# A change to a kernel

A Trainium2 kernel in raw Bass. Each change is traced through the code before it is run; then its result is given, and at the end why.

## The inputs

From the reference program:

~~~python
kernel_name = 'mk_gnn_resnorm_d4_gnn_r8_9f2984'
~~~

The reference program's inputs, by name, type and shape:

~~~text
x: float32 [6250, 64]
src: int32 [200000]
dst: int32 [200000]
edge_attr_16: float32 [200000, 16]
edge_attr_64: float32 [200000, 64]
edge_weight1: float32 [200000, 1]
L0_gnn_u: float32 [1, 64]
L0_gnn_W1: float32 [64, 256]
L0_gnn_b1: float32 [256]
L0_gnn_W2: float32 [256, 64]
L0_gnn_b2: float32 [64]
L1_gnn_u: float32 [16, 1]
L1_gnn_W1: float32 [257, 128]
L1_gnn_b1: float32 [128]
L1_gnn_W2: float32 [128, 64]
L1_gnn_b2: float32 [64]
L1_gnn_gamma: float32 [64]
L1_gnn_beta: float32 [64]
L2_gnn_W1: float32 [128, 64]
L2_gnn_b1: float32 [64]
L2_gnn_W2: float32 [64, 64]
L2_gnn_b2: float32 [64]
L2_gnn_Wg: float32 [64, 64]
L2_gnn_bg: float32 [64]
L3_gnn_W_l: float32 [64, 64]
L3_gnn_b_l: float32 [64]
L3_gnn_W_r: float32 [64, 64]
L3_gnn_b_r: float32 [64]
L3_gnn_W_e: float32 [16, 64]
L3_gnn_att: float32 [4, 16]
L3_gnn_bias: float32 [64]
L3_gnn_gamma: float32 [64]
L3_gnn_beta: float32 [64]
~~~

## The kernel

This version passes the check below. Parts that the changes do not touch are left out, as marked.

~~~python
import itertools
import numpy as np
import concourse.bass as bass
from concourse import mybir
from contextlib import ExitStack
F32 = mybir.dt.float32
I32 = mybir.dt.int32
BF16 = mybir.dt.bfloat16
ALU = mybir.AluOpType
ACT = mybir.ActivationFunctionType
AX = mybir.AxisListType
ds = bass.ds
P = 128
N = 6250
E = 200000
D = 64
H = E // 2
NJ = -(-N // P)
NP = P * NJ
FULLP, LASTJ = N // NJ, N % NJ
W = 512
C = 4
# ... lines 23 to 28 left out
SR, SC = 64, E // 64
KR, KC, KT = 1600, 125, 40
# ... lines 31 to 33 left out
HEADS, HC, ED = 4, 16, 16
# ... lines 35 to 49 left out
    def __init__(self, it, base, unroll=UNROLL):
        self.it, self.base, self.unroll = it, base, unroll
# ... lines 52 to 63 left out
        for lag, step in steps:
# ... lines 65 to 80 left out
def each_group(eng, *steps):
    run_ticks(eng, 0, NG + 1 + max(lag for lag, _ in steps), steps)
def wait_from(eng, sem, value):
    if not isinstance(value, int) or value > 0:
        eng.wait_ge(sem, value)
# ... lines 86 to 90 left out
def both_halves(table, row, width):
    rows = table.rearrange("(h r) f -> r h f", h=2)[ds(row, width), :, :]
    return rows.rearrange("(p c) h f -> p h c f", c=C)
# ... lines 94 to 102 left out
def turn_to_features(nc, bank, by_edges, g, ident, q=P):
    for cc in range(C):
        mm = nc.tensor.transpose(bank[0:q, cc * P:cc * P + g.p], by_edges[0:g.p, cc, :, :].rearrange("p h f -> p (h f)"), ident[0:g.p, 0:g.p])
    return mm
def turn_in_order(nc, bank, by_edges, g, ident):
    for cc in range(C):
        mm = nc.tensor.transpose(by_place(bank, g)[:, :, cc], by_edges[0:g.p, cc, :, :].rearrange("p h f -> p (h f)"), ident[0:g.p, 0:g.p])
    return mm
def turn_to_edges(nc, bank, t, g, ident):
    for cc in range(C):
        mm = nc.tensor.transpose(bank[0:g.p, cc, :], by_place(t, g)[:, :, cc], ident[:, :])
    return mm
def build(nc, x, src, dst, ea16, ea64, ew, w0a, b0a, w0b, b0b, u1, w1a, b1a, w1b, b1b, g1, be1,
          w2a, b2a, w2b, b2b, w2g, b2g, wl, bl, wr, br, we, att, bias3, g3, be3, out):
    ctx = ExitStack()
    with ctx:
        def dram(name, shape, dt):
            return nc.dram_tensor(name, shape, dt, kind="Internal").ap()
        t1 = dram("t1", [E, 2 * D], F32)
        t2 = dram("t2", [E, D], F32)
        t3 = dram("t3", [E, T3], F32)
        start2 = dram("start2", [E, D], F32)
        start3 = dram("start3", [E, D], F32)
        wsum = dram("wsum", [E, 1], F32)
        srcs = dram("srcs", [E, 1], I32)
        dsts = dram("dsts", [E, 1], I32)
# ... lines 129 to 134 stand in the diff
        def ps(c, name, shape, dt=F32):
            return c.enter_context(nc.psum_tensor(f"{name}_{next(serial)}", shape, dt))
        def sem(c, name):
            c.sems.append(nc.alloc_semaphore(f"{name}_{next(serial)}"))
            return c.sems[-1]
        X = sb(ctx, "X", [P, NJ, D])
        ident = sb(ctx, "ident", [P, P])
        nid = sb(ctx, "nid", [P, NJ])
# ... lines 143 to 145 left out
        prime = sb(ctx, "prime", [P, 1])
        ix3, ix4 = (sb(ctx, n, [P, NG + 1, 2, C], I32) for n in ("ix3", "ix4"))
        order = [{k: sb(ctx, f"{k}{o}", [P, NJ], dt) for k, dt in
                  (("first", I32), ("last", I32), ("span", F32), ("cnt", F32))} for o in range(2)]
        with Stage(nc) as c:
            si, di = (sb(c, n, [P, SF], I32) for n in ("si", "di"))
            flip = sb(c, "flip", [P, LOGN - ROW + 1])
            ends = Ends(nc, sb, ps, sem, c, 0, dst, order[0], nid, rowlast)
            ends_1 = Ends(nc, sb, ps, sem, c, 1, srcs, order[1], nid, rowlast, ends)
            blank = Blank(nc, sb, sem, c, start2)
            with Stage(nc) as cc:
                setup(nc, sb, ps, sem, x, src, dst, X, ident, nid, valid, sel2, si, di, flip,
                      Marks(nc, sb, ps, sem, cc, 0, dst, marks, ident, ew, wsum), ends)
# ... lines 159 to 168 stand in the diff
    cut = FULLP // 16 * 16
    for a, b in ((0, cut), (cut, FULLP)):
        yield slice(a, b), NJ, flat[a * NJ:b * NJ, :].rearrange("(p j) f -> p j f", j=NJ)
    yield slice(FULLP, FULLP + 1), LASTJ, flat[FULLP * NJ:N, :].rearrange("(p j) f -> p j f", j=LASTJ)
ROW = LOGN - 7
def network():
    for k in range(1, LOGN + 1):
# ... lines 176 to 192 left out
def setup(nc, sb, ps, sem, x, src, dst, X, ident, nid, valid, sel2, si, di, flip, marks, ends):
    with Stage(nc) as c:
        nodei = sb(c, "nodei", [P, NJ], I32)
        parti = sb(c, "parti", [P, 1], I32)
        bits = sb(c, "bits", [P, LOGN - ROW + 2], I32)
# ... lines 198 to 201 left out
        with nc.Block() as block:
            @block.sync
            def _(sp):
# ... lines 205 to 208 left out
                for t, k in ((si, src), (di, dst)):
                    for part, rows in sort_rows(k):
                        sp.dma_start(t[part, 0:rows.shape[1]], rows).then_inc(pairs_in, 16)
                sp.wait_ge(cleared, 3)
                for s, j, rows in node_rows(x):
                    sp.dma_start(X[s, 0:j, :], rows).then_inc(nodes_in, 16)
# ... lines 215 to 218 left out
            def _(pool):
                nc.gpsimd.memset(zerop[:, :], 0.0).then_inc(made, 1)
                nc.gpsimd.memset(ones2[:, :], 1.0).then_inc(made, 1)
                nc.gpsimd.iota(nodei[:, :], pattern=[[1, NJ]], base=0, channel_multiplier=NJ).then_inc(made, 1)
                nc.gpsimd.iota(parti[:, :], pattern=[[0, 1]], base=0, channel_multiplier=1).then_inc(made, 1)
                pool.wait_ge(made, 4)
                nc.gpsimd.affine_select(out=ident[:, :], in_=zerop[:, :], compare_op=ALU.not_equal, fill=1.0, base=0,
                                        pattern=[[-1, P]], channel_multiplier=1).then_inc(made, 1)
                nc.gpsimd.affine_select(out=sel2g[:, :], in_=ones2[:, :], compare_op=ALU.is_ge, fill=0.0, base=0,
                                        pattern=[[1, P]], channel_multiplier=-D).then_inc(made, 1)
                pool.wait_ge(made, 6)
                nc.gpsimd.affine_select(out=sel2f[:, :], in_=sel2g[:, :], compare_op=ALU.is_ge, fill=0.0, base=D - 1,
                                        pattern=[[-1, P]], channel_multiplier=D).then_inc(made, 1)
            @block.vector
            def _(dve):
# ... lines 234 to 242 left out
                for k in range(ROW, LOGN):
                    at = k - ROW + 1
# ... lines 245 to 259 left out
    cut = full // 16 * 16
# ... lines 261 to 273 left out
def sort_and_edge_sums(nc, sb, ps, sem, si, di, flip, srcs, dsts, ends, ends_1, marks_1, blank, indices, ea64, marks, t1, wsum, wn, ident, sel2):
# ... lines 275 to 280 left out
    with Stage(nc) as c:
# ... lines 282 to 287 left out
        rows = [sb(c, f"rows{i}", [P, 2, C, 2, D]) for i in range(2)]
# ... lines 289 to 294 left out
        stored = [sem(c, f"stored{i}") for i in range(2)]
        turned, spread, feats, summed, maxed, rowed, drained = (
# ... lines 297 to 473 left out
class Marks:
    def __init__(self, nc, sb, ps, sem, c, o, key, marks, ident, ew=None, wsum=None):
        self.nc, self.o, self.flat, self.marks, self.ident, self.ew, self.wsum = nc, o, key.rearrange("e o -> (e o)"), marks, ident, ew, wsum
        self.edge = sb(c, "edge", [SR, SC + 1], I32)
        self.mark = sb(c, "mark", [SR, SC])
# ... lines 479 to 489 left out
    def load(self, sp):
        rows = self.flat.rearrange("(p f) -> p f", f=SC)
        sp.dma_start(self.edge[:, 1:SC + 1], rows).then_inc(self.edges_in, 16)
        with self.nc.allow_non_contiguous_dma(reason="one key of each row"):
# ... lines 494 to 538 left out
class Ends:
    def __init__(self, nc, sb, ps, sem, c, o, key, info, nid, rowlast, lent=None):
        self.nc, self.key, self.info, self.nid, self.rowlast = nc, key, info, nid, rowlast[o]
# ... lines 542 to 549 left out
        self.below1, self.below2, self.below3, self.row, self.upto, self.before = (
            sb(c, n, [P, NJ]) for n in ("below1", "below2", "below3", "row", "upto", "before"))
# ... lines 552 to 559 left out
        with self.nc.allow_non_contiguous_dma(reason="the last key of each block"):
# ... lines 561 to 569 left out
    def fetch_rows(self, pool):
# ... lines 571 to 574 left out
        for j in range(NJ):
            nc.gpsimd.indirect_dma_start(self.rows1[:, j, :], None, self.rowlast, bass.IndirectOffsetOnAxis(ap=self.index1[:, j:j + 1], axis=0),
                                         bounds_check=KT - 1, oob_is_err=False).then_inc(self.rows_in, 16)
    def fetch_keys(self, pool):
        nc = self.nc
        pool.wait_ge(self.v, 7)
        for j in range(NJ):
            nc.gpsimd.indirect_dma_start(self.rows2[:, j, :], None, self.key.rearrange("(r s) o -> r (s o)", s=KC),
                                         bass.IndirectOffsetOnAxis(ap=self.index2[:, j:j + 1], axis=0),
                                         bounds_check=KR - 1, oob_is_err=False).then_inc(self.keys_in, 16)
        pool.wait_ge(self.v, 12)
        with nc.allow_non_contiguous_dma(reason="one count of each partition"):
# ... lines 587 to 589 left out
    def link(self, dve, n, ins):
        ins.then_inc(self.v, 1)
        dve.wait_ge(self.v, n)
# ... lines 593 to 603 left out
        self.link(dve, 6, nc.vector.scalar_tensor_tensor(out=self.row[:, :], in0=self.below1[:, :], scalar=float(KT), in1=self.below2[:, :],
                                                         op0=ALU.mult, op1=ALU.add))
# ... lines 606 to 611 left out
        self.link(dve, 10, nc.vector.scalar_tensor_tensor(out=self.upto[:, :], in0=self.row[:, :], scalar=float(KC), in1=self.below3[:, :],
                                                          op0=ALU.mult, op1=ALU.add))
        self.link(dve, 11, nc.vector.tensor_copy(self.before[:, 1:NJ], self.upto[:, 0:NJ - 1]))
        self.link(dve, 12, nc.vector.memset(self.before[0:1, 0:1], 0.0))
    def finish(self, dve):
        nc, info = self.nc, self.info
# ... lines 618 to 632 left out
UNITS = [(4 * u, min(4, NJ - 4 * u)) for u in range(-(-NJ // 4))]
# ... lines 634 to 639 left out
def column_of(vector):
    return vector.rearrange("(p o) -> p o", o=1)
def norm(nc, sb, sem, ahead, t, o, behind):
    with Stage(nc) as c:
        s_sum, s_mean, s_sq, s_var, s_sd, s_rs = (sb(c, n, [P, NJ]) for n in ("s_sum", "s_mean", "s_sq", "s_var", "s_sd", "s_rs"))
        chain, root = sem(c, "chain"), sem(c, "root")
        with nc.Block() as block:
            @block.vector
            def _(dve):
                count = [0]
                def link(ins):
                    count[0] += 1
                    ins.then_inc(chain, 1)
                    dve.wait_ge(chain, count[0])
                for f in ahead:
                    link(f(nc.vector))
                link(nc.vector.tensor_reduce(s_sum[:, :], t[:, :, :], AX.X, ALU.add))
                link(nc.vector.tensor_scalar(s_mean[:, :], s_sum[:, :], 1.0 / D, None, ALU.mult))
                link(nc.vector.tensor_tensor(o[:, :, :], t[:, :, :], per_node(s_mean), ALU.subtract))
                link(nc.vector.tensor_tensor(t[:, :, :], o[:, :, :], o[:, :, :], ALU.mult))
                link(nc.vector.tensor_reduce(s_sq[:, :], t[:, :, :], AX.X, ALU.add))
                link(nc.vector.tensor_scalar(s_var[:, :], s_sq[:, :], 1.0 / D, EPS, ALU.mult, ALU.add))
                dve.wait_ge(root, 1)
                link(nc.vector.reciprocal(s_rs[:, :], s_sd[:, :]))
                link(nc.vector.tensor_tensor(o[:, :, :], o[:, :, :], per_node(s_rs), ALU.mult))
# ... lines 665 to 667 left out
            def _(act):
                act.wait_ge(chain, len(ahead) + 6)
# ... lines 670 to 680 left out
        for k in range(a, b):
            sp.dma_start(self.flat[:, k * self.width:(k + 1) * self.width], self.zeros[:, :]).then_inc(self.filled, 16)
    def wait(self, eng):
        eng.wait_ge(self.filled, 16 * 100)
def gather_rows(pool, nc, dest, width, table, index, counted):
    for j in range(NJ):
        nc.gpsimd.indirect_dma_start(dest[:, j, :], None, table, bass.IndirectOffsetOnAxis(ap=index[:, j:j + 1], axis=0),
# ... lines 688 to 729 stand in the diff
                if 0 <= t - lag < NU:
# ... lines 731 to 740 stand in the diff
            @block.sync
            def _(sp):
                sp.dma_start(carry[:, :], source[H - 1:H, :].to_broadcast((P, width))).then_inc(small_in, 16)
                sp.dma_start(keyi[:, :], key[H:H + 1, :].to_broadcast((P, 1))).then_inc(small_in, 16)
                if mlp:
                    sp.dma_start(W1[:, :], w0a).then_inc(weights_in, 16)
                    sp.dma_start(W2[:, :, :], w0b.rearrange("(q p) f -> p q f", q=2)).then_inc(weights_in, 16)
                    with nc.allow_non_contiguous_dma(reason="biases by partition"):
                        sp.dma_start(B1[:, :], b0a.rearrange("(q p) -> p q", q=2)).then_inc(weights_in, 16)
# ... lines 750 to 757 stand in the diff
                    sp.dma_start(V2[:, :], w1b).then_inc(weights_in, 16)
                    sp.dma_start(GA[:, :], row_of(g1)).then_inc(weights_in, 16)
                    sp.dma_start(BE[:, :], row_of(be1)).then_inc(weights_in, 16)
                for h, w in enumerate(weights):
                    sp.dma_start(WW[:, h * D:(h + 1) * D], w).then_inc(small_in, 16)
                    if biases:
                        sp.dma_start(BIAS[:, h * D:(h + 1) * D], row_of(biases[h])).then_inc(small_in, 16)
# ... lines 765 to 774 stand in the diff
                        nc.gpsimd.indirect_dma_start(G[:, j, :], None, source, bass.IndirectOffsetOnAxis(ap=info["last"][:, j:j + 1], axis=0),
                                                     bounds_check=E - 1, oob_is_err=False).then_inc(rows_in[u], 16)
                for u, (a, k) in enumerate(UNITS):
                    pool.wait_ge(rowed, u + 1)
# ... lines 779 to 784 stand in the diff
                    n, (a, k) = turn_no[kind, u], UNITS[u]
                    wait_from(pe, copies, n - 1)
                    for j in range(k):
                        mm = nc.tensor.transpose(p_turn[n % 2][0:rows_of, j * P:(j + 1) * P], columns(j), ident[:, :])
                    mm.then_inc(turns, 1)
                def table_rows(u):
                    a, k = UNITS[u]
                    pe.wait_ge(copies, turn_no["z", u] + 1)
                    wait_from(pe, rowed, u)
                    for j in range(k):
                        mm = nc.tensor.matmul(p_tab[:, j, :], fz[u % 2][:, j * P:(j + 1) * P], WW[:, :], start=True, stop=True)
                    mm.then_inc(tabbed, 1)
                def hidden_1(u):
                    n, (a, k) = hid_no["g", u], UNITS[u]
                    pe.wait_ge(copies, turn_no["x", u] + 1)
                    wait_from(pe, acts, n - 1)
                    nc.tensor.matmul(p_hid[n % 2][:, 0:k * P], V1a[:, :], fa[u % 2][:, 0:k * P], start=True, stop=False)
                    nc.tensor.matmul(p_hid[n % 2][:, 0:k * P], V1b[:, :], fx[u % 2][:, 0:k * P], start=False, stop=True).then_inc(hids, 1)
                def hidden_0(u):
                    a, k = UNITS[u]
                    pe.wait_ge(copies, turn_no["0", u] + 1)
                    for q in range(2):
                        n = hid_no[str(q), u]
# ... lines 808 to 829 stand in the diff
                    turn("a", u, lambda j: G[:, a + j, :], P)
                    pe.wait_ge(x1s, u + 1)
                    turn("x", u, lambda j: XM[:, a + j, :], P)
                def turn_0(u):
                    pe.wait_ge(z0s, u + 1)
                    turn("0", u, lambda j: z0[u % 2][:, j, :], D)
                def turn_z(u):
# ... lines 837 to 858 stand in the diff
                    n, (a, k) = turn_no[kind, u], UNITS[u]
                    act.wait_ge(turns, n + 1)
                    nc.scalar.activation(to[0:rows_of, 0:k * P], p_turn[n % 2][0:rows_of, 0:k * P], ACT.Copy).then_inc(copies, 1)
                def to_rows(u):
                    a, k = UNITS[u]
                    act.wait_ge(tabbed, u + 1)
                    nc.scalar.activation(rows[:, a:a + k, :], p_tab[:, 0:k, :], ACT.Copy).then_inc(rowed, 1)
# ... lines 866 to 890 stand in the diff
                    copy("x", u, fx[u % 2], P)
                def copy_0(u):
                    wait_from(act, hids, hid_no["1", u - 2] + 1 if u > 1 else 0)
                    copy("0", u, f0[u % 2], D)
                def copy_z(u):
                    wait_from(act, tabbed, u - 1)
                    copy("z", u, fz[u % 2], D)
                def square_0(u):
                    k = UNITS[u][1]
                    act.wait_ge(ys, u + 1)
                    wait_from(act, v0s, u - 1)
                    nc.scalar.activation(sq0[u % 2][:, 0:k, :], yc[u % 2][:, 0:k, :], ACT.Square, scale=0.125).then_inc(q0s, 1)
                def square_2(u):
                    k = UNITS[u][1]
                    act.wait_ge(zs, u + 1)
                    wait_from(act, v2s, u - 1)
                    nc.scalar.activation(sq2[u % 2][:, 0:k, :], zc[u % 2][:, 0:k, :], ACT.Square, scale=0.125).then_inc(q2s, 1)
                def root_0(u):
                    a, k = UNITS[u]
                    act.wait_ge(v0s, u + 1)
                    nc.scalar.activation(s_sd[:, a:a + k], s_var[:, a:a + k], ACT.Sqrt, bias=eps[:, 0:1]).then_inc(d0s, 1)
                def root_1(u):
                    a, k = UNITS[u]
                    act.wait_ge(v1s, u + 1)
                    nc.scalar.activation(s_sd[:, a:a + k], s_var[:, a:a + k], ACT.Sqrt, bias=eps[:, 0:1]).then_inc(d1s, 1)
                def root_2(u):
                    a, k = UNITS[u]
                    act.wait_ge(v2s, u + 1)
                    nc.scalar.activation(s_sd[:, a:a + k], s_var[:, a:a + k], ACT.Sqrt, bias=eps[:, 0:1]).then_inc(d2s, 1)
                if mlp:
                    act.wait_ge(weights_in, 16 * 14)
# ... lines 922 to 934 stand in the diff
                def link(ins):
                    count[0] += 1
                    ins.then_inc(chain, 1)
                    dve.wait_ge(chain, count[0])
                def mark(ins):
                    count[0] += 1
                    ins.then_inc(chain, 1)
                def mean_of(t, a, k):
                    link(nc.vector.tensor_reduce(s_sum[:, a:a + k], t[:, 0:k, :], AX.X, ALU.add))
                    link(nc.vector.tensor_scalar(s_mean[:, a:a + k], s_sum[:, a:a + k], 1.0 / D, None, ALU.mult))
                def inverse(a, k):
                    link(nc.vector.reciprocal(s_rs[:, a:a + k], s_sd[:, a:a + k]))
                def spread_0(u):
                    a, k = UNITS[u]
                    dve.wait_ge(q0s, u + 1)
                    nc.vector.tensor_reduce(s_var[:, a:a + k], sq0[u % 2][:, 0:k, :], AX.X, ALU.add).then_inc(v0s, 1)
                def spread_1(u):
                    a, k = UNITS[u]
                    dve.wait_ge(q1s, u + 1)
                    nc.vector.tensor_reduce(s_var[:, a:a + k], sq1[u % 2][:, 0:k, :], AX.X, ALU.add).then_inc(v1s, 1)
                def spread_2(u):
                    a, k = UNITS[u]
                    dve.wait_ge(q2s, u + 1)
                    nc.vector.tensor_reduce(s_var[:, a:a + k], sq2[u % 2][:, 0:k, :], AX.X, ALU.add).then_inc(v2s, 1)
                def z_0(u):
# ... lines 960 to 971 stand in the diff
                    a, k = UNITS[u]
                    dve.wait_ge(ys, u + 1)
                    dve.wait_ge(d0s, u + 1)
                    inverse(a, k)
                    nc.vector.tensor_tensor(XM[:, a:a + k, 0:D], yc[u % 2][:, 0:k, :], bn(s_rs[:, a:a + k], k), ALU.mult).then_inc(x1s, 1)
                def combine(u):
                    a, k = UNITS[u]
                    dve.wait_ge(rows_in[u], 16 * k)
                    mark(nc.vector.tensor_tensor(G[:, a:a + k, 0:D], G[:, a:a + k, 0:D], SC[:, a:a + k, :], ALU.add))
                    link(nc.vector.tensor_tensor(G[:, a:a + k, D:2 * D], G[:, a:a + k, D:2 * D], MC[:, a:a + k, :], ALU.max))
                    nc.vector.tensor_tensor(XM[:, a:a + k, D:2 * D], G[:, a:a + k, 0:D], bn(per[:, a:a + k], k), ALU.mult).then_inc(ms, 1)
                def centre_1(u):
                    a, k = UNITS[u]
                    dve.wait_ge(d1s, u + 1)
                    dve.wait_ge(x1s, u + 1)
# ... lines 987 to 994 stand in the diff
                                                        op0=ALU.mult, op1=ALU.add))
                    mean_of(z[u % 2], a, k)
                    nc.vector.tensor_tensor(zc[u % 2][:, 0:k, :], z[u % 2][:, 0:k, :], bn(s_mean[:, a:a + k], k), ALU.subtract).then_inc(zs, 1)
                def pooled(u):
                    a, k = UNITS[u]
                    dve.wait_ge(rows_in[u], 16 * k)
                    wait_from(dve, q2s, u - 1)
                    wait_from(dve, xs, u - 1)
                    link(nc.vector.tensor_tensor(G[:, a:a + k, :], G[:, a:a + k, :], SC[:, a:a + k, :], ALU.add))
                    link(nc.vector.tensor_tensor(G[:, a:a + k, :], G[:, a:a + k, :], bn(per[:, a:a + k], k), ALU.mult))
                    link(nc.vector.tensor_tensor(z[u % 2][:, 0:k, :], G[:, a:a + k, :], X[:, a:a + k, :], ALU.add))
                    mean_of(z[u % 2], a, k)
                    nc.vector.tensor_tensor(zc[u % 2][:, 0:k, :], z[u % 2][:, 0:k, :], bn(s_mean[:, a:a + k], k), ALU.subtract).then_inc(zs, 1)
                def scale_2(u):
                    a, k = UNITS[u]
                    dve.wait_ge(zs, u + 1)
                    dve.wait_ge(d2s, u + 1)
                    inverse(a, k)
                    nc.vector.tensor_tensor(X[:, a:a + k, :], zc[u % 2][:, 0:k, :], bn(s_rs[:, a:a + k], k), ALU.mult).then_inc(xs, 1)
                def biased_rows(u):
                    a, k = UNITS[u]
                    dve.wait_ge(tabbed, u + 1)
                    nc.vector.tensor_tensor(rows[:, a:a + k, :], p_tab[:, 0:k, :], BIAS[:, :].unsqueeze(1).to_broadcast((P, k, 2 * D)), ALU.add).then_inc(rowed, 1)
# ... lines 1018 to 1024 stand in the diff
                    link(nc.vector.tensor_tensor(safe[:, :], iszero[:, :], w, ALU.add))
                    link(nc.vector.reciprocal(inv[:, :], safe[:, :]))
                    link(nc.vector.tensor_tensor(quot[:, :], w, inv[:, :], ALU.mult))
                    link(nc.vector.scalar_tensor_tensor(out=factor[:, :], in0=quot[:, :], scalar=1.0, in1=nz[:, :], op0=ALU.add, op1=ALU.mult))
# ... lines 1029 to 1055 stand in the diff
                        due(t, (FEW + 1, spread_2), (FEW + 5, biased_rows), (FEW + 2, scale_2), (FEW, pooled))
def edges_3(nc, sb, ps, sem, ix, marks, tabg, start, prime, next_start, t2, ident, b2a, w2b, b2b, w2g, b2g):
    MARKS, LAGS, ROUND = 8, 5, 8
    with Stage(nc) as c:
        zeros = sb(c, "zeros", [P, 2, C * D])
        blank, blanked = sem(c, "blank"), sem(c, "blanked")
        W2, WG, W2T, WF = (sb(c, n, [P, P]) for n in ("W2", "WG", "W2T", "WF"))
        B1, B2, BG, BF = (sb(c, n, [P, 1]) for n in ("B1", "B2", "BG", "BF"))
# ... lines 1064 to 1067 left out
        rows = [sb(c, f"rows{i}", [P, 2, C, D]) for i in range(2)]
        p_gate = ps(c, "p_gate", [P, C * P])
        p_first, p_got, p_inter = ([ps(c, f"{n}{i}", [P, C * P]) for i in range(2)] for n in ("p_first", "p_got", "p_inter"))
        p_out = ps(c, "p_out", [P, C, P])
        zeroed, weights_in, folds, folded = (sem(c, n) for n in ("zeroed", "weights_in", "folds", "folded"))
        first_in, got_in = ([sem(c, f"{n}{i}") for i in range(AHEAD)] for n in ("first_in", "got_in"))
        mk_in = [sem(c, f"mk_in{i}") for i in range(MARKS)]
        stored = [sem(c, f"stored{i}") for i in range(2)]
        (turned_first, turned_got, owned, added, relued, mixed, scored, gates, products, summed, rowed, drained) = (
            sem(c, n) for n in ("turned_first", "turned_got", "owned", "added", "relued", "mixed",
                                "scored", "gates", "products", "summed", "rowed", "drained"))
        def each(eng, *steps):
            run_ticks(eng, 0, NG + 1 + max(lag for lag, _ in steps), steps, MARKS + LAGS, ROUND)
        with nc.Block() as block:
            @block.sync
            def _(sp):
                sp.wait_ge(zeroed, 2)
                for h in range(2):
                    at = slice(h * D, (h + 1) * D)
                    for t, w in ((W2, w2b), (WG, w2g)):
                        sp.dma_start(t[at, at], w).then_inc(weights_in, 16)
                    with nc.allow_non_contiguous_dma(reason="biases by partition"):
                        for t, b in ((B1, b2a), (B2, b2b), (BG, b2g)):
                            sp.dma_start(t[at, :], column_of(b)).then_inc(weights_in, 16)
                def load(g):
                    s, m, row = g.slot(AHEAD), g.slot(MARKS), snapped(sp, g.row)
                    wait_from(sp, summed, g.n - MARKS + 1)
                    for h in range(2):
                        at = slice(h * D, (h + 1) * D)
                        sp.dma_start(mk[m][at, 0:g.w], marks[1][h, 0:1, ds(row, g.w)].to_broadcast((D, g.w))).then_inc(mk_in[m], 16)
# ... lines 1098 to 1147 left out
            def _(act):
# ... lines 1149 to 1154 left out
                def to_rows(g):
# ... lines 1156 to 1209 left out
def edges_4(nc, sb, ps, sem, ix, ea16, marks, tabg, start, prime, t3, ident, sel2, we, att):
    R = 2 * HEADS
    with Stage(nc) as c:
# ... lines 1213 to 1225 left out
        rows = [sb(c, f"rows{i}", [P, 2, C, T3]) for i in range(2)]
# ... lines 1227 to 1229 left out
        zeroed, made, weights_in = (sem(c, n) for n in ("zeroed", "made", "weights_in"))
        first_in, got_in, mk_in = ([sem(c, f"{n}{i}") for i in range(AHEAD)] for n in ("first_in", "got_in", "mk_in"))
        stored = [sem(c, f"stored{i}") for i in range(2)]
# ... lines 1233 to 1237 left out
        with nc.Block() as block:
# ... lines 1239 to 1256 left out
            def _(pool):
# ... lines 1258 to 1260 left out
                nc.gpsimd.affine_select(out=second[:, :], in_=onesr[:, :], compare_op=ALU.is_equal, fill=0.0, base=-1,
                                        pattern=[[-HC, R]], channel_multiplier=1).then_inc(made, 1)
# ... lines 1263 to 1435 left out
        rows = sb(c, "rows", [P, NJ, T3])
# ... lines 1437 to 1445 left out
        cleared, rows_in, small_in, chain, fed, exped, totals, rooted = (
            sem(c, n) for n in ("cleared", "rows_in", "small_in", "chain", "fed", "exped", "totals", "rooted"))
# ... lines 1448 to 1460 left out
                def link(ins):
                    count[0] += 1
                    ins.then_inc(chain, 1)
                    dve.wait_ge(chain, count[0])
# ... lines 1465 to 1563 left out
~~~

## The check

Each version is built for the chip and then run in the instruction-level simulator with its race detector on. The run must end, and the outputs must be finite and agree with the reference within bounds. A version can fail by a data race, a semaphore race, a deadlock, NaN or inf, wrong values, a read of memory that it has not written, or a refusal by the build. The simulator fills memory that was never written with NaN and refuses most reads of bytes that still belong to an earlier tile.

## Change 1, to the kernel above

~~~diff
--- before.py
+++ after.py
@@ -129,6 +129,7 @@
         rowlast = [dram(f"rowlast{o}", [KT, KT], I32) for o in range(2)]
         marks = dram("marks", [2, 2, 2, H], BF16)
         tabg = [dram(f"tabg{i}", [NP, D], F32) for i in range(2)]
+        tabo = [dram(f"tabo{i}", [NP, D], F32) for i in range(2)]
         serial = itertools.count()
         def sb(c, name, shape, dt=F32):
             return c.enter_context(nc.sbuf_tensor(f"{name}_{next(serial)}", shape, dt))
@@ -159,10 +160,10 @@
             marks_1 = Marks(nc, sb, ps, sem, c, 1, srcs, marks, ident)
             sort_and_edge_sums(nc, sb, ps, sem, si, di, flip, srcs, dsts, ends, ends_1, marks_1, blank, ((dsts, ix3), (src, ix4)),
                                ea64, marks, t1, wsum, wn, ident, sel2)
-        node_chain(nc, sb, ps, sem, X, order[0], order[1], srcs, nid, ident, prime, t1, (w2a[D:2 * D, :], w2a[0:D, :]), None, tabg[0], start2,
+        node_chain(nc, sb, ps, sem, X, order[0], order[1], srcs, nid, ident, prime, t1, (w2a[D:2 * D, :], w2a[0:D, :]), None, tabg[0], tabo[0], start2,
                    (wn, w0a, b0a, w0b, b0b, u1, w1a, b1a, w1b, b1b, g1, be1))
         edges_3(nc, sb, ps, sem, ix3, marks, tabg[0], start2, prime, start3, t2, ident, b2a, w2b, b2b, w2g, b2g)
-        node_chain(nc, sb, ps, sem, X, order[1], order[0], dst, nid, ident, prime, t2, (wl, wr), (bl, br), tabg[1], start3)
+        node_chain(nc, sb, ps, sem, X, order[1], order[0], dst, nid, ident, prime, t2, (wl, wr), (bl, br), tabg[1], tabo[1], start3)
         edges_4(nc, sb, ps, sem, ix4, ea16, marks, tabg[1], start3, prime, t3, ident, sel2, we, att)
         finish_4(nc, sb, ps, sem, X, order[0], t3, valid, bias3, g3, be3, out)
 def node_rows(flat):
@@ -688,42 +689,40 @@
                                      bounds_check=E - 1, oob_is_err=False).then_inc(counted, 16)
 def bn(t, k, width=D):
     return t.unsqueeze(2).to_broadcast((P, k, width))
-def node_chain(nc, sb, ps, sem, X, info, info_next, key, nid, ident, prime, source, weights, biases, tabg, start, mlp=None):
+def node_chain(nc, sb, ps, sem, X, info, info_next, key, nid, ident, prime, source, weights, biases, tabg, tabo, start, mlp=None):
     width = 2 * D if mlp else D
-    FEW = 11 if mlp else 0
+    FEW = 13 if mlp else 0
     NU = len(UNITS)
     with Stage(nc) as c:
         G, rows = sb(c, "G", [P, NJ, width]), sb(c, "rows", [P, NJ, 2 * D])
         carry, SC = sb(c, "carry", [P, width]), sb(c, "SC", [P, NJ, D])
         WW, BIAS = sb(c, "WW", [D, 2 * D]), sb(c, "BIAS", [P, 2 * D])
-        keyi, keyf, oh = sb(c, "keyi", [P, 1], I32), sb(c, "keyf", [P, 1]), sb(c, "oh", [P, NJ])
+        keyi, feature, at, place = (sb(c, n, [P, 1], I32) for n in ("keyi", "feature", "at", "place"))
         atleast, per, eps = sb(c, "atleast", [P, NJ]), sb(c, "per", [P, NJ]), sb(c, "eps", [P, 1])
         s_sum, s_mean, s_var, s_sd, s_rs = (sb(c, n, [P, NJ]) for n in ("s_sum", "s_mean", "s_var", "s_sd", "s_rs"))
         z, zc, sq2 = ([sb(c, f"{n}{i}", [P, 4, D]) for i in range(2)] for n in ("z", "zc", "sq2"))
         fz = [sb(c, f"fz{i}", [D, 4 * P]) for i in range(2)]
         p_turn, p_hid = ([ps(c, f"{n}{i}", [P, 4 * P]) for i in range(2)] for n in ("p_turn", "p_hid"))
-        p_o0, p_o1 = ps(c, "p_o0", [P, 4, D]), ps(c, "p_o1", [P, 2, 4, D])
-        p_tab, p_prime = ps(c, "p_tab", [P, 4, 2 * D]), ps(c, "p_prime", [P, 1])
+        p_tab, p_y0, p_y1 = ps(c, "p_tab", [P, 4, 2 * D]), ps(c, "p_y0", [P, 4, D]), [ps(c, f"p_y1{i}", [P, 4, D]) for i in range(2)]
         cleared, small_in, weights_in, chain, ready = (sem(c, n) for n in ("cleared", "small_in", "weights_in", "chain", "ready"))
         rows_in = [sem(c, f"rows_in{u}") for u in range(NU)]
         turns, copies, hids, acts = (sem(c, n) for n in ("turns", "copies", "hids", "acts"))
-        zs, q2s, v2s, d2s, xs, tabbed, rowed, primed, firsts, stored = (
-            sem(c, n) for n in ("zs", "q2s", "v2s", "d2s", "xs", "tabbed", "rowed", "primed", "firsts", "stored"))
+        zs, q2s, v2s, d2s, xs, tabbed, rowed, placed, primed, firsts, stored = (
+            sem(c, n) for n in ("zs", "q2s", "v2s", "d2s", "xs", "tabbed", "rowed", "placed", "primed", "firsts", "stored"))
         if mlp:
             wn, w0a, b0a, w0b, b0b, u1, w1a, b1a, w1b, b1b, g1, be1 = mlp
             MC, XM = sb(c, "MC", [P, NJ, D]), sb(c, "XM", [P, NJ, 2 * D])
             GA, BE = sb(c, "GA", [P, D]), sb(c, "BE", [P, D])
-            W1, W2, B1, b2row = sb(c, "W1", [D, 2 * P]), sb(c, "W2", [P, 2, D]), sb(c, "B1", [P, 2]), sb(c, "b2row", [1, D])
-            V1a, V1b, V2, c2row = sb(c, "V1a", [P, P]), sb(c, "V1b", [P, P]), sb(c, "V2", [P, D]), sb(c, "c2row", [1, D])
+            W1, W2, B1, B2 = sb(c, "W1", [D, 2 * P]), sb(c, "W2", [P, 2, D]), sb(c, "B1", [P, 2]), sb(c, "B2", [D, 1])
+            V1a, V1b, V2, C2 = sb(c, "V1a", [P, P]), sb(c, "V1b", [P, P]), sb(c, "V2", [P, D]), sb(c, "C2", [D, 1])
             VU, UB, C1, C1B = (sb(c, n, [P, 1]) for n in ("VU", "UB", "C1", "C1B"))
-            V2C, v2m, c2m = sb(c, "V2C", [P, D]), sb(c, "v2m", [P, 2]), sb(c, "c2m", [1, 2])
-            ones1, b2four, c2four = sb(c, "ones1", [1, P]), sb(c, "b2four", [1, 4, D]), sb(c, "c2four", [1, 4, D])
+            V2C, v2m, C2C, even = sb(c, "V2C", [P, D]), sb(c, "v2m", [P, 2]), sb(c, "C2C", [D, 1]), sb(c, "even", [D, D])
             nz, iszero, safe, inv, quot, factor, reset = (sb(c, n, [P, NJ]) for n in ("nz", "iszero", "safe", "inv", "quot", "factor", "reset"))
-            z0, r0, y, yc, sq0, sq1, v = ([sb(c, f"{n}{i}", [P, 4, D]) for i in range(2)] for n in ("z0", "r0", "y", "yc", "sq0", "sq1", "v"))
-            f0 = [sb(c, f"f0{i}", [D, 4 * P]) for i in range(2)]
+            z0, y, yc, sq0, sq1, v = ([sb(c, f"{n}{i}", [P, 4, D]) for i in range(2)] for n in ("z0", "y", "yc", "sq0", "sq1", "v"))
+            f0, r0, r1 = ([sb(c, f"{n}{i}", [D, 4 * P]) for i in range(2)] for n in ("f0", "r0", "r1"))
             h0, h1, fa, fx, hg = ([sb(c, f"{n}{i}", [P, 4 * P]) for i in range(2)] for n in ("h0", "h1", "fa", "fx", "hg"))
-            z0s, o0s, r0s, ys, q0s, v0s, d0s, x1s, ms, o1s, o1_free, q1s, v1s, d1s = (
-                sem(c, n) for n in ("z0s", "o0s", "r0s", "ys", "q0s", "v0s", "d0s", "x1s", "ms", "o1s", "o1_free", "q1s", "v1s", "d1s"))
+            z0s, y0s, y1s, ys, q0s, v0s, d0s, x1s, ms, meant, y0_free, y1_free, q1s, v1s, d1s = (
+                sem(c, n) for n in ("z0s", "y0s", "y1s", "ys", "q0s", "v0s", "d0s", "x1s", "ms", "meant", "y0_free", "y1_free", "q1s", "v1s", "d1s"))
         TICKS = range(NU + FEW + 7)
         def due(t, *steps):
             for lag, step in steps:
@@ -731,10 +730,10 @@
                     step(t - lag)
         turn_no, hid_no = {}, {}
         for t in TICKS:
-            for kind, lag in (("a", 7), ("x", 7), ("0", 1), ("z", FEW + 3)):
+            for kind, lag in (("a", 8), ("x", 8), ("0", 1), ("z", FEW + 3)):
                 if 0 <= t - lag < NU and (mlp or kind == "z"):
                     turn_no[kind, t - lag] = len(turn_no)
-            for kind, lag in (("g", 8), ("0", 2), ("1", 2)):
+            for kind, lag in (("p", 10), ("g", 9), ("o", 3), ("0", 2), ("1", 2)):
                 if 0 <= t - lag < NU and mlp:
                     hid_no[kind, t - lag] = len(hid_no)
         with nc.Block() as block:
@@ -750,8 +749,9 @@
                         sp.dma_start(C1[:, :], column_of(b1a)).then_inc(weights_in, 16)
                         sp.dma_start(VU[:, :], w1a[4 * D:4 * D + 1, :].rearrange("o f -> f o")).then_inc(weights_in, 16)
                     sp.dma_start(UB[:, :], u1[0:1, 0:1].to_broadcast((P, 1))).then_inc(weights_in, 16)
-                    sp.dma_start(b2row[:, :], b0b.rearrange("(o f) -> o f", o=1)).then_inc(weights_in, 16)
-                    sp.dma_start(c2row[:, :], b1b.rearrange("(o f) -> o f", o=1)).then_inc(weights_in, 16)
+                    with nc.allow_non_contiguous_dma(reason="biases by partition"):
+                        sp.dma_start(B2[:, :], column_of(b0b)).then_inc(weights_in, 16)
+                        sp.dma_start(C2[:, :], column_of(b1b)).then_inc(weights_in, 16)
                     sp.dma_start(V1a[:, :], w1a[D:3 * D, :]).then_inc(weights_in, 16)
                     sp.dma_start(V1b[0:D, :], w1a[0:D, :]).then_inc(weights_in, 16)
                     sp.dma_start(V1b[D:P, :], w1a[3 * D:4 * D, :]).then_inc(weights_in, 16)
@@ -765,10 +765,12 @@
                 for u, (a, k) in enumerate(UNITS):
                     sp.wait_ge(rowed, u + 1)
                     sp.dma_start(tabg.rearrange("(p j) f -> p j f", j=NJ)[:, a:a + k, :], rows[:, a:a + k, 0:D]).then_inc(stored, 16)
-                sp.wait_ge(stored, 16 * NU)
+                    sp.dma_start(tabo.rearrange("(p j) f -> p j f", j=NJ)[:, a:a + k, :], rows[:, a:a + k, D:2 * D]).then_inc(stored, 16)
+                sp.wait_ge(primed, 16)
                 sp.wait_ge(firsts, 16 * NJ)
             @block.gpsimd
             def _(pool):
+                nc.gpsimd.iota(feature[:, :], pattern=[[0, 1]], base=0, channel_multiplier=1).then_inc(placed, 1)
                 pool.wait_ge(cleared, 1)
                 for u, (a, k) in enumerate(UNITS):
                     for j in range(a, a + k):
@@ -779,6 +781,10 @@
                     for j in range(a, a + k):
                         nc.gpsimd.indirect_dma_start(start, bass.IndirectOffsetOnAxis(ap=info_next["first"][:, j:j + 1], axis=0), rows[:, j, D:2 * D], None,
                                                      bounds_check=E - 1, oob_is_err=False).then_inc(firsts, 16)
+                pool.wait_ge(placed, 4)
+                pool.wait_ge(stored, 32 * NU)
+                nc.gpsimd.indirect_dma_start(prime[:, :], None, tabo.rearrange("r f -> (r f)").rearrange("(n o) -> n o", o=1),
+                                             bass.IndirectOffsetOnAxis(ap=place[:, 0:1], axis=0), bounds_check=NP * D - 1, oob_is_err=False).then_inc(primed, 16)
             @block.tensor
             def _(pe):
                 def turn(kind, u, columns, rows_of):
@@ -808,22 +814,30 @@
                         wait_from(pe, acts, n - 1)
                         nc.tensor.matmul(p_hid[n % 2][:, 0:k * P], W1[:, q * P:(q + 1) * P], f0[u % 2][:, 0:k * P], start=True, stop=True).then_inc(hids, 1)
                 def out_1(u):
-                    a, k = UNITS[u]
+                    n, (a, k) = hid_no["p", u], UNITS[u]
                     pe.wait_ge(acts, hid_no["g", u] + 1)
-                    wait_from(pe, o1_free, u - 1)
-                    nc.tensor.matmul(p_o1[:, u % 2, 0:k, :], ones1[:, :], c2four[:, 0:k, :], start=True, stop=False)
+                    wait_from(pe, acts, n - 1)
+                    nc.tensor.matmul(p_hid[n % 2][0:D, 0:k * P], V2C[:, :], hg[u % 2][:, 0:k * P], start=True, stop=True).then_inc(hids, 1)
+                def out_0(u):
+                    n, (a, k) = hid_no["o", u], UNITS[u]
+                    pe.wait_ge(acts, hid_no["1", u] + 1)
+                    wait_from(pe, acts, n - 1)
+                    nc.tensor.matmul(p_hid[n % 2][0:D, 0:k * P], W2[:, 0, :], h0[u % 2][:, 0:k * P], start=True, stop=False)
+                    nc.tensor.matmul(p_hid[n % 2][0:D, 0:k * P], W2[:, 1, :], h1[u % 2][:, 0:k * P], start=False, stop=True).then_inc(hids, 1)
+                def nodes_0(u):
+                    a, k = UNITS[u]
+                    pe.wait_ge(acts, hid_no["o", u] + 1)
+                    wait_from(pe, y0_free, u)
                     for j in range(k):
-                        mm = nc.tensor.matmul(p_o1[:, u % 2, j, :], hg[u % 2][:, j * P:(j + 1) * P], V2C[:, :], start=False, stop=j == k - 1)
-                    mm.then_inc(o1s, 1)
-                def out_0(u):
-                    a, k = UNITS[u]
-                    pe.wait_ge(acts, hid_no["1", u] + 1)
-                    wait_from(pe, r0s, u)
-                    nc.tensor.matmul(p_o0[:, 0:k, :], ones1[:, :], b2four[:, 0:k, :], start=True, stop=False)
+                        mm = nc.tensor.transpose(p_y0[:, j, :], r0[u % 2][:, j * P:(j + 1) * P], ident[0:D, 0:D])
+                    mm.then_inc(y0s, 1)
+                def nodes_1(u):
+                    a, k = UNITS[u]
+                    pe.wait_ge(acts, hid_no["p", u] + 1)
+                    wait_from(pe, y1_free, u - 1)
                     for j in range(k):
-                        nc.tensor.matmul(p_o0[:, j, :], h0[u % 2][:, j * P:(j + 1) * P], W2[:, 0, :], start=False, stop=False)
-                        mm = nc.tensor.matmul(p_o0[:, j, :], h1[u % 2][:, j * P:(j + 1) * P], W2[:, 1, :], start=False, stop=j == k - 1)
-                    mm.then_inc(o0s, 1)
+                        mm = nc.tensor.transpose(p_y1[u % 2][:, j, :], r1[u % 2][:, j * P:(j + 1) * P], ident[0:D, 0:D])
+                    mm.then_inc(y1s, 1)
                 def turn_sums(u):
                     a = UNITS[u][0]
                     pe.wait_ge(ms, u + 1)
@@ -837,22 +851,18 @@
                     a = UNITS[u][0]
                     pe.wait_ge(xs, u + 1)
                     turn("z", u, lambda j: X[:, a + j, :], D)
-                def prime_rows(u):
-                    a, k = UNITS[u]
-                    pe.wait_ge(rowed, u + 1)
-                    for j in range(a, a + k):
-                        mm = nc.tensor.matmul(p_prime[:, :], rows[:, j, :], oh[:, j:j + 1], start=j == 0, stop=j == NJ - 1)
-                    mm.then_inc(primed, 1)
                 pe.wait_ge(small_in, 64 + 32 * bool(biases))
-                pe.wait_ge(ready, 3 if mlp else 1)
                 if mlp:
                     pe.wait_ge(weights_in, 16 * 14)
+                    pe.wait_ge(chain, 2)
+                    nc.tensor.matmul(p_y0[0:D, 0, 0:1], even[:, :], C2[:, :], start=True, stop=True).then_inc(meant, 1)
+                    pe.wait_ge(ready, 3)
                 for t in TICKS:
                     if mlp:
-                        due(t, (FEW + 4, table_rows), (8, hidden_1), (2, hidden_0), (9, out_1), (3, out_0), (7, turn_sums), (1, turn_0),
-                            (FEW + 3, turn_z), (FEW + 6, prime_rows))
+                        due(t, (FEW + 4, table_rows), (10, out_1), (9, hidden_1), (3, out_0), (2, hidden_0), (4, nodes_0), (11, nodes_1),
+                            (8, turn_sums), (1, turn_0), (FEW + 3, turn_z))
                     else:
-                        due(t, (FEW + 4, table_rows), (FEW + 3, turn_z), (FEW + 6, prime_rows))
+                        due(t, (FEW + 4, table_rows), (FEW + 3, turn_z))
             @block.scalar
             def _(act):
                 def copy(kind, u, to, rows_of):
@@ -866,25 +876,30 @@
                 def gelu(u):
                     n, (a, k) = hid_no["g", u], UNITS[u]
                     act.wait_ge(hids, n + 1)
-                    wait_from(act, o1s, u - 1)
+                    wait_from(act, hids, hid_no["p", u - 2] + 1 if u > 1 else 0)
                     nc.scalar.activation(hg[u % 2][:, 0:k * P], p_hid[n % 2][:, 0:k * P], ACT.Gelu, bias=C1B[:, 0:1]).then_inc(acts, 1)
                 def relus(u):
                     a, k = UNITS[u]
-                    wait_from(act, o0s, u - 1)
+                    wait_from(act, hids, hid_no["o", u - 2] + 1 if u > 1 else 0)
                     for q, h in enumerate((h0, h1)):
                         n = hid_no[str(q), u]
                         act.wait_ge(hids, n + 1)
                         nc.scalar.activation(h[u % 2][:, 0:k * P], p_hid[n % 2][:, 0:k * P], ACT.Relu, bias=B1[:, q:q + 1]).then_inc(acts, 1)
                 def square_1(u):
                     k = UNITS[u][1]
-                    act.wait_ge(o1s, u + 1)
+                    act.wait_ge(y1s, u + 1)
                     wait_from(act, v1s, u - 1)
-                    nc.scalar.activation(sq1[u % 2][:, 0:k, :], p_o1[:, u % 2, 0:k, :], ACT.Square, scale=0.125).then_inc(q1s, 1)
+                    nc.scalar.activation(sq1[u % 2][:, 0:k, :], p_y1[u % 2][:, 0:k, :], ACT.Square, scale=0.125).then_inc(q1s, 1)
                 def relu_0(u):
-                    k = UNITS[u][1]
-                    act.wait_ge(o0s, u + 1)
-                    wait_from(act, ys, u - 1)
-                    nc.scalar.activation(r0[u % 2][:, 0:k, :], p_o0[:, 0:k, :], ACT.Relu).then_inc(r0s, 1)
+                    n, (a, k) = hid_no["o", u], UNITS[u]
+                    act.wait_ge(hids, n + 1)
+                    wait_from(act, y0s, u - 1)
+                    nc.scalar.activation(r0[u % 2][:, 0:k * P], p_hid[n % 2][0:D, 0:k * P], ACT.Relu, bias=B2[:, 0:1]).then_inc(acts, 1)
+                def bias_1(u):
+                    n, (a, k) = hid_no["p", u], UNITS[u]
+                    act.wait_ge(hids, n + 1)
+                    wait_from(act, y1s, u - 1)
+                    nc.scalar.activation(r1[u % 2][:, 0:k * P], p_hid[n % 2][0:D, 0:k * P], ACT.Identity, bias=C2C[:, 0:1]).then_inc(acts, 1)
                 def copy_sums(u):
                     wait_from(act, hids, hid_no["g", u - 2] + 1 if u > 1 else 0)
                     copy("a", u, fa[u % 2], P)
@@ -922,13 +937,10 @@
                     act.wait_ge(ready, 3)
                 for t in TICKS:
                     if mlp:
-                        due(t, (8, gelu), (2, relus), (3, relu_0), (9, square_1), (7, copy_sums), (1, copy_0), (FEW + 4, to_rows), (FEW + 3, copy_z),
-                            (5, root_0), (10, root_1), (FEW + 1, root_2), (4, square_0), (FEW, square_2))
+                        due(t, (10, bias_1), (9, gelu), (3, relu_0), (2, relus), (11, square_1), (8, copy_sums), (1, copy_0), (FEW + 4, to_rows), (FEW + 3, copy_z),
+                            (6, root_0), (12, root_1), (FEW + 1, root_2), (5, square_0), (FEW, square_2))
                     else:
                         due(t, (FEW + 1, root_2), (FEW + 3, copy_z), (FEW, square_2))
-                act.wait_ge(primed, NU)
-                nc.scalar.activation(prime[:, :], p_prime[:, :], ACT.Copy).then_inc(ready, 1)
-                act.wait_ge(ready, 4 if mlp else 2)
             @block.vector
             def _(dve):
                 count = [0]
@@ -960,12 +972,16 @@
                     a, k = UNITS[u]
                     wait_from(dve, turns, turn_no["0", u - 2] + 1 if u > 1 else 0)
                     nc.vector.tensor_tensor(z0[u % 2][:, 0:k, :], X[:, a:a + k, :], bn(factor[:, a:a + k], k), ALU.mult).then_inc(z0s, 1)
+                def open_0(u):
+                    a, k = UNITS[u]
+                    dve.wait_ge(y0s, u + 1)
+                    wait_from(dve, ys, u - 1)
+                    nc.vector.tensor_tensor(y[u % 2][:, 0:k, :], p_y0[:, 0:k, :], X[:, a:a + k, :], ALU.add).then_inc(y0_free, 1)
                 def centre_0(u):
                     a, k = UNITS[u]
-                    dve.wait_ge(r0s, u + 1)
+                    dve.wait_ge(y0_free, u + 1)
                     wait_from(dve, q0s, u - 1)
                     wait_from(dve, x1s, u - 1)
-                    link(nc.vector.tensor_tensor(y[u % 2][:, 0:k, :], r0[u % 2][:, 0:k, :], X[:, a:a + k, :], ALU.add))
                     mean_of(y[u % 2], a, k)
                     nc.vector.tensor_tensor(yc[u % 2][:, 0:k, :], y[u % 2][:, 0:k, :], bn(s_mean[:, a:a + k], k), ALU.subtract).then_inc(ys, 1)
                 def scale_0(u):
@@ -987,8 +1003,8 @@
                     wait_from(dve, q2s, u - 1)
                     wait_from(dve, xs, u - 1)
                     inverse(a, k)
-                    nc.vector.tensor_tensor(v[0][:, 0:k, :], p_o1[:, u % 2, 0:k, :], bn(s_rs[:, a:a + k], k), ALU.mult).then_inc(o1_free, 1)
-                    dve.wait_ge(o1_free, u + 1)
+                    nc.vector.tensor_tensor(v[0][:, 0:k, :], p_y1[u % 2][:, 0:k, :], bn(s_rs[:, a:a + k], k), ALU.mult).then_inc(y1_free, 1)
+                    dve.wait_ge(y1_free, u + 1)
                     link(nc.vector.tensor_tensor(v[1][:, 0:k, :], v[0][:, 0:k, :], GA[:, :].unsqueeze(1).to_broadcast((P, k, D)), ALU.mult))
                     link(nc.vector.tensor_tensor(v[0][:, 0:k, :], v[1][:, 0:k, :], BE[:, :].unsqueeze(1).to_broadcast((P, k, D)), ALU.add))
                     link(nc.vector.scalar_tensor_tensor(out=z[u % 2][:, 0:k, :], in0=XM[:, a:a + k, 0:D], scalar=2.0, in1=v[0][:, 0:k, :],
@@ -1018,7 +1034,7 @@
                 nc.vector.memset(G[:, :, :], 0.0).then_inc(cleared, 1)
                 link(nc.vector.memset(eps[:, :], EPS))
                 if mlp:
-                    link(nc.vector.memset(ones1[:, :], 1.0))
+                    link(nc.vector.memset(even[:, :], 1.0 / D))
                     w = wn[:, :, 0]
                     mark(nc.vector.tensor_scalar(nz[:, :], w, 0.0, None, ALU.not_equal))
                     link(nc.vector.tensor_scalar(iszero[:, :], w, 0.0, None, ALU.is_equal))
@@ -1029,27 +1045,28 @@
                     z_0(0)
                     z_0(1)
                     dve.wait_ge(weights_in, 16 * 14)
-                    mark(nc.vector.tensor_copy(b2four[:, :, :], b2row[:, :].unsqueeze(1).to_broadcast((1, 4, D))))
-                    mark(nc.vector.tensor_reduce(v2m[:, 0:1], V2[:, :], AX.X, ALU.add))
-                    link(nc.vector.tensor_reduce(c2m[:, 0:1], c2row[:, :], AX.X, ALU.add))
-                    mark(nc.vector.tensor_scalar(v2m[:, 1:2], v2m[:, 0:1], 1.0 / D, None, ALU.mult))
-                    link(nc.vector.tensor_scalar(c2m[:, 1:2], c2m[:, 0:1], 1.0 / D, None, ALU.mult))
+                    link(nc.vector.tensor_reduce(v2m[:, 0:1], V2[:, :], AX.X, ALU.add))
+                    link(nc.vector.tensor_scalar(v2m[:, 1:2], v2m[:, 0:1], 1.0 / D, None, ALU.mult))
                     mark(nc.vector.tensor_scalar(V2C[:, :], V2[:, :], v2m[:, 1:2], None, ALU.subtract))
-                    mark(nc.vector.tensor_scalar(c2four[:, :, :], c2row[:, :].unsqueeze(1).to_broadcast((1, 4, D)), c2m[:, 1:2], None, ALU.subtract))
+                    dve.wait_ge(meant, 1)
+                    nc.vector.tensor_tensor(C2C[:, :], C2[:, :], p_y0[0:D, 0, 0:1], ALU.subtract).then_inc(ready, 1)
                     link(nc.vector.tensor_scalar(reset[:, :], info["span"][:, :], -1.0, -NEG, ALU.add, ALU.mult))
                     nc.vector.scalar_tensor_tensor(out=C1B[:, :], in0=VU[:, :], scalar=UB[:, 0:1], in1=C1[:, :], op0=ALU.mult, op1=ALU.add).then_inc(ready, 1)
                     nc.vector.tensor_copy(s_sum[:, 0:1], reset[:, 0:1]).then_inc(ready, 1)
                 link(nc.vector.tensor_scalar(atleast[:, :], info["cnt"][:, :], 1.0, None, ALU.max))
                 link(nc.vector.reciprocal(per[:, :], atleast[:, :]))
                 dve.wait_ge(small_in, 64 + 32 * bool(biases))
-                link(nc.vector.tensor_copy(keyf[:, :], keyi[:, :]))
-                nc.vector.tensor_scalar(oh[:, :], nid[:, :], keyf[:, 0:1], None, ALU.is_equal).then_inc(ready, 1)
+                dve.wait_ge(placed, 1)
+                nc.vector.tensor_scalar(at[:, :], keyi[:, :], 6, None, ALU.logical_shift_left).then_inc(placed, 1)
+                nc.vector.tensor_scalar(feature[:, :], feature[:, :], D - 1, None, ALU.bitwise_and).then_inc(placed, 1)
+                dve.wait_ge(placed, 3)
+                nc.vector.tensor_tensor(place[:, :], at[:, :], feature[:, :], ALU.bitwise_or).then_inc(placed, 1)
                 link(nc.vector.tensor_tensor(SC[:, :, :], per_node(info["span"]), per_feature(carry[:, 0:D]), ALU.mult))
                 if mlp:
                     link(nc.vector.tensor_tensor(MC[:, :, :], per_node(reset), per_feature(carry[:, D:2 * D]), ALU.add))
                 for t in TICKS:
                     if mlp:
-                        due(t, (5, spread_0), (10, spread_1), (FEW + 1, spread_2), (6, scale_0), (FEW + 2, scale_2), (11, centre_1), (6, combine), (4, centre_0))
+                        due(t, (5, open_0), (6, spread_0), (12, spread_1), (FEW + 1, spread_2), (7, scale_0), (5, centre_0), (FEW + 2, scale_2), (13, centre_1), (7, combine))
                         if t > 1:
                             due(t, (0, z_0))
                     else:
~~~

### Trace

1. The hunks, in order.
- `build`: DRAM `tabo0`, `tabo1` [NP, D]; both `node_chain` calls pass one.
- Allocation: FEW 11→13; `keyf`, `oh` go; `feature`, `at`, `place` come. PSUM `p_o0`, `p_o1`, `p_prime` become `p_y0` and two `p_y1`. `r0`, `r1` become [D, 4P]; `even`, `B2`, `C2`, `C2C` come; semaphores `y0s`, `y1s`, `meant`, `y0_free`, `y1_free`, `placed`.
- Numbering: turn lags a, x 7→8; hid kinds p, g, o, 0, 1.
- sync: bias columns; a second store per unit on `stored`; the final wait is on `primed`.
- gpsimd: iota, and a gather into `prime`.
- tensor: `out_1` and `out_0` go through `p_hid`; `nodes_0`, `nodes_1`; a mean matmul; `prime_rows` goes.
- scalar: `relu_0`, `bias_1` and new lags; the `prime` copy goes.
- vector: `open_0`, the centring of C2, the index of `prime`.

2. Is `prime` the same value? The old matmul gave prime[p] = rows[key[H]][p], p in 0..127. The new index is key*64 | (p & 63) into `tabo`, which holds columns D:2D at row p*NJ+j. Partitions 64..127 get rows[key][D + p-64], exactly the old value. Partitions 0..63 now get the same half where they got columns 0:D before. Old columns 0:D are the `tabg` table, while starts come from `rows[:, j, D:2 * D]`; an initial value for half 0 would have been of the wrong table, so half 0 cannot have depended on it if edge 0 begins a node. The scan line that uses `prime` is left out; the values are finite.

3. Index arithmetic: keyi ≤ 6249, shifted by 6 is 399936, or 63 gives 399999; the bound is 6272*64-1 = 401407. The Trainium skill's page on DVE scalar operands says that shifts and logical operations are exact on raw bits, so the int32 operands do no harm. `placed`: iota 1, DVE waits 1, shift and mask give 3, DVE waits 3, or gives 4, pool waits 4. No other increment can meet any of these early.

4. Is `tabo` landed when gathered? NU = 13 units, two stores each: 26*16 = 416 = `32 * NU`. The wait is for the full total, so stores in flight together on one semaphore cannot satisfy it in part. sync then waits `primed` 16, which follows every `stored` increment, so dropping its own `stored` wait loses nothing. Each unit's `rowed` wait covers both stores, and all 128 partitions of `rows` are stored.

5. Start-up. `weights_in`: W1, W2, B1, C1, VU, UB, B2, C2, V1a, V1b twice, V2, GA, BE = 14, as waited. `link` of eps gives chain 1, of `even` chain 2, each waited on DVE, so PE's `chain, 2` means `even` is written. even.T @ C2 is the mean on 64 partitions; `meant` orders the DVE read of `p_y0`. `ready` takes C2C, C1B, s_sum = 3, and PE and ACT wait 3. V2C is only marked, but the next link's cumulative count covers it before C1B. In the second call nobody waits on `ready`; the removed PE wait guarded only `oh`, and `WW` is under `small_in`.

6. Do hid numbers match issue? In a full tick with base n, the table gives p=n, g=n+1, o=n+2, 0=n+3, 1=n+4. PE issues out_1, hidden_1, out_0, hidden_0 with q 0, 1; ACT issues bias_1, gelu, relu_0, relus. Same order, so acts ≥ n-1 frees the slot that hid n-2 used. In tick 2 only hids 0 and 1 exist; in tick 3 o=2, 0=3, 1=4, and out_0(0) waits acts 2, both relus of tick 2. Turns are a, x, 0, z on PE and copy_sums, copy_0, copy_z on ACT, also equal.

7. Can it cycle? In tick t, hid 1 needs acts n+3, that is bias_1, gelu and relu_0 of tick t, whose hids PE issues earlier in the tick. bias_1(u) needs nodes_1(u-2), tick u+9; relu_0(u) needs nodes_0(u-2), tick u+2: both earlier. nodes_0(u) at u+4 needs open_0(u-1), DVE tick u+4, which needs nodes_0(u-1) at u+3. nodes_1(u) at u+11 needs centre_1(u-2), DVE tick u+11, whose `d1s` comes from ACT tick u+10. square_1 precedes copy_sums on ACT, and nodes_1 precedes turn_sums on PE, so a turn waiting for copies is not behind its own supplier. On DVE, scale_0(u-2) stands before centre_0(u) in tick u+5, and scale_2(u-2) before centre_1(u) in tick u+13. DVE otherwise needs PE and ACT only from earlier ticks. The last lag is FEW+4 = 17; the last tick, 13+13+7-1 = 32, exceeds 12+17 = 29. No cycle.

8. Reuse of buffers. r0: `y0s, u - 1` means nodes_0(u-2) read it. r1: `y1s` likewise. hg: hids p(u-2); h0, h1: hids o(u-2), whose increment sits on the second matmul. y: `ys, u - 1`. p_y0: `y0_free, u`, and DVE's own `y0_free, u + 1` orders the read of y. p_y1: `y1_free, u - 1` comes from centre_1(u-2), which follows square_1 through q1s, v1s, d1s. The s_var and s_sd columns: spread_1 at lag 12 follows scale_0's `d0s` at lag 7; spread_2 at 14 follows centre_1's `d1s` at 13.

9. Shapes and algebra. V2C [P, D] stationary and hg [P, kP] moving give [D, kP]; the transpose of [D, P] with `ident[0:D, 0:D]` gives [P, D]. Bias is now per partition on ACT: relu(W2.h + b2) and V2C.hg + C2 - mean, both equal to before. `open_0` has one PSUM input and one SBUF input.

10. PSUM: p_turn 2, p_hid 2, p_tab 1, p_y0 1, p_y1 2 make 8 banks if each tensor is given whole banks; the allocator's lines are not printed. Even if the 1 KiB tensors were packed, no group in them accumulates, so cleared written-bits would harm nothing; a bank collision would then be possible. The old single `p_o1` was 2048 bytes, two slots in one bank; two separate tensors part those accesses. SBUF: r0, r1 take 8192 bytes where r0 took 2048, less about 3.3 KB of removed rows; a sum of the visible buffers is near 192 KB against 208 KiB, not tight.

11. Weighing: no certain fault was found. The riskiest new access is the gather from `tabo` into `prime`, closed by `pool.wait_ge(stored, 32 * NU)` and `sp.wait_ge(primed, 16)`. What remains is the unseen use of prime's lower half and the PSUM placement. The forecast is a pass.

Verdict before the run: it passes the check (chance of passing: 84 in 100).

### Result

The version passed the check. It also gave the right result on a Trainium2 chip.

## Why change 1 passed

A near version deadlocked:

~~~text
DeadlockException: Deadlock detected!
simulate(): machine quiescent with 24 timeline(s) still parked — deadlock:
  core 0 I-7537: parked on SemWait { wait: SyncWait { sync_type: semaphore, id: 128, ant_name: Some("rowed_227"), wait_mode: sem_ge_imm, wait_value: Some(1), wait_reg: None }, receive_overhead_ns: 0 }
  core 0 I-7730: parked on SemWait { wait: SyncWait { sync_type: semaphore, id: 128, ant_name: Some("rowed_227"), wait_mode: sem_ge_imm, wait_value: Some(1), wait_reg: None }, receive_overhead_ns: 8 }
[cut]
~~~

From that version to this one:

~~~diff
--- before.py
+++ after.py
@@ -692,5 +692,5 @@
 def node_chain(nc, sb, ps, sem, X, info, info_next, key, nid, ident, prime, source, weights, biases, tabg, tabo, start, mlp=None):
     width = 2 * D if mlp else D
-    FEW = 14 if mlp else 0
+    FEW = 13 if mlp else 0
     NU = len(UNITS)
     with Stage(nc) as c:
~~~

The point that `FEW` decides is `wait_from(dve, xs, u - 1)` in `centre_1`: before it rewrites `zc[u % 2]`, it needs `scale_2(u-2)`, which reads that buffer and sits on the same in-order Vector queue. `centre_1` has the fixed lag 13, while `scale_2` has `FEW + 2`. With `FEW = 13 if mlp else 0`, `scale_2(u-2)` falls in tick u-2+15 = u+13, the tick of `centre_1(u)`, and the `due` list names `(FEW + 2, scale_2)` before `(13, centre_1)`. The increment is therefore issued first. For u = 2 both stand in tick 15.

The near version differs only in `FEW = 14`. `scale_2(0)` then moves to tick 16, while `centre_1(2)` stays in tick 15 and waits for `xs` to reach 1. That increment is behind it on its own queue, so Vector stops for ever.

No `xs` means no `turn_z`, no table rows and no `to_rows`. That fits the message: instructions parked on `rowed_227` at value 1, likely the sync and gpsimd waits `rowed, u + 1` for u = 0. The visible message lines name these victims, not the Vector wait.

The rule comes from the code, with the strict FIFO of VectorE from the Trainium skill: a wait must not precede, on its own queue, the only increment that meets it.

The trace in hindsight. Step 7 decided it: "scale_2(u-2) before centre_1(u) in tick u+13" is exactly the order that the near version breaks. Recounted: 2 + 13 = 15 for `centre_1(2)` and 0 + 15 = 15 for `scale_2(0)`. The trace did not say that no tick is spare here, so that raising `FEW` by one breaks the order, nor rank it as riskiest; step 11 chose the `prime` gather instead. Step 1 calls the wait on `primed` the final one of sync, but `sp.wait_ge(firsts, 16 * NJ)` still follows it. Step 2 rested on left-out lines for the use of the lower half of `prime`, and step 10 on an unprinted allocator; the pass settles both for the simulator, and the right result on a chip supports them there.

To carry over. When a software pipeline mixes lags written as constants with lags built on a parameter, recompute for each wait on a same-engine increment which tick holds each, and within one tick which the list issues first.
